# A change to a kernel

A Trainium2 kernel in raw Bass. Each change is traced through the code before it is run; then its result is given, and at the end why.

## The inputs

From the reference program:

~~~python
kernel_name = 'mk_prb_d2_jaxref_r8_3bb18f'
~~~

The reference program's inputs, by name, type and shape:

~~~text
L0_attn_x: float32 [8, 512, 128]
L0_attn_ddlerp_w: float32 [128, 128]
L0_attn_mix_r: float32 [128]
L0_attn_mix_k: float32 [128]
L0_attn_mix_v: float32 [128]
L0_attn_mix_g: float32 [128]
L0_attn_mix_w: float32 [128]
L0_attn_r_w: float32 [128, 128]
L0_attn_k_w: float32 [128, 128]
L0_attn_v_w: float32 [128, 128]
L0_attn_g_w: float32 [128, 128]
L0_attn_w_w: float32 [128, 128]
L0_attn_out_w: float32 [128, 128]
L0_attn_gn_weight: float32 [128]
L0_attn_gn_bias: float32 [128]
L0_ffn_w_qr: float32 [4, 128]
L0_ffn_w_kvr: float32 [4, 128]
L0_ffn_w_q: float32 [4, 512, 128]
L0_ffn_w_kv: float32 [4, 1024, 128]
L0_ffn_w_out: float32 [4, 128, 512]
L0_ffn_null_kv: float32 [2, 4, 8, 1, 64]
L0_ffn_null_token: float32 [1, 1, 128]
L1_attn_W_in: float32 [128, 136]
L1_attn_b_in: float32 [136]
L1_attn_W_g: float32 [136, 8]
L1_attn_b_g: float32 [8]
L1_attn_W_out: float32 [136, 128]
L1_attn_b_out: float32 [128]
L1_ffn_Wq: float32 [128, 2560]
L1_ffn_Wkv: float32 [128, 5120]
L1_ffn_Ws: float32 [128, 40]
L1_ffn_Wd: float32 [128, 40]
L1_ffn_Wo: float32 [64, 640]
~~~

## The kernel

This version passes the check below. Parts that the changes do not touch are left out, as marked.

~~~python
from contextlib import ExitStack
import concourse.bass as bass
from concourse import mybir
F32 = mybir.dt.float32
I32 = mybir.dt.int32
ALU = mybir.AluOpType
ACT = mybir.ActivationFunctionType
X = mybir.AxisListType.X
P = 128
B, T, D = 8, 512, 128
NT = T // P
LN_EPS = 1e-5
AH, ADH = 16, 8
GN_EPS = 0.00064
NPAIR = 4
G, NQ, NK = 4, 128, 64
H, DH = 8, 64
HP = H // 2
# ... lines 19 to 22 left out
E, TOPK = 5, 3
KINDS = 3
CW = H * DH
SCALE = DH ** -0.5
# ... lines 27 to 32 stand in the diff
        self.banks, self.filled_sem, self.freed = banks, filled, freed
        self.at = {name: n for n, (name, _) in enumerate(units)}
        self.reader = [reader for _, reader in units]
    def bank(self, name):
        return self.banks[self.at[name] % len(self.banks)]
    def filled(self, name):
        return self.filled_sem, self.at[name] + 1
    def _read(self, n):
        who = self.reader[n]
        return self.freed[who], sum(1 for r in self.reader[:n + 1] if r == who)
    def free_for(self, name):
        n = self.at[name] - len(self.banks)
        return self._read(n) if n >= 0 else None
    def free_sem(self, name):
        return self.freed[self.reader[self.at[name]]]
    def was_read(self, name):
        return self._read(self.at[name])
def chunk_kind(c):
    return c // (KINDS * E), c // E % KINDS, c % E
def l0_slots():
# ... lines 53 to 55 left out
    more = [[("kv", 1)], [("wsum", 0)], [("scan", 1)], [("prod", 1)], [("kv", 2)], [("wsum", 1)],
            [("scan", 2)], [("prod", 2)]]
# ... lines 58 to 64 stand in the diff
    for g in range(G):
        a.append([("vwe", g)] + more.get(4 * g, []))
        a.append([("o", g)] + ([("pt", g + 1)] if g + 1 < G else []) + more.get(4 * g + 1, []))
# ... lines 68 to 94 stand in the diff
    for s, w in zip(l1, weight):
        while k < len(l0) and k < done / total * len(l0) + 0.5:
# ... lines 97 to 103 left out
def layers(nc, x, ddw, mixes, projw, gnw, gnb, qkr, wqn, wkn, wvn, won, nkT, nvT, null_token,
           winT, winT8, wcat, wg, wg8, bin_, bin8, bg, wout, wout9, wqkv, wsd, wor, out):
    ctx = ExitStack()
    with ctx:
        def sb(name, shape, dt=F32):
            return ctx.enter_context(nc.sbuf_tensor(name, shape, dt))
# ... lines 110 to 116 stand in the diff
        r_d = nc.dram_tensor("r_scratch", (D, T), F32, kind="Internal").ap()
        ident = sb("ident", [P, P])
# ... lines 119 to 138 left out
        wor_s = sb("wor_s", [P, 3, D])
# ... lines 140 to 144 left out
        xTp = sb("xTp", [P, T + 1])
# ... lines 146 to 180 left out
        x1 = sb("x1", [P, NT, D])
# ... lines 182 to 185 left out
        wins = sb("wins", [P, NT * 2 * H * E])
        yg = sb("yg", [P, E * CW])
        qk = sb("qk", [P, 2, HP, T])
        vv = sb("vv", [P, NT, CW])
        pr = sb("pr", [P, 3, T])
        beat = pr[:, 1, 0:NT * 2 * H * (E - 1)]
        pt = sb("pt", [P, 2, NT, P])
        oo = sb("oo", [P, 2, CW])
        zT = sb("zT", [P, 3, P])
        nmax = sb("nmax", [P, NATT])
        den = sb("den", [P, NATT])
        rden = sb("rden", [P, NATT])
# ... lines 198 to 202 left out
        lw = sb("lw", [P, 4 * B])
        MAGIC = 0x5F3759DF
# ... lines 205 to 223 stand in the diff
        r_fill = ssem("r_fill"); r_act = ssem("r_act"); r_dve = ssem("r_dve")
        yT_fill = ssem("yT_fill"); yT_read = ssem("yT_read"); att_fill = ssem("att_fill")
# ... lines 226 to 230 left out
        sel_ready = ssem("sel_ready"); selT_ready = ssem("selT_ready")
        smt_done = ssem("smt_done"); sig_ready = ssem("sig_ready")
# ... lines 233 to 247 stand in the diff
        p_units += [(f"fold{k}", "act") for k in range(4 * G)]
        p_units += [("u", "act"), ("nvw", "act"), ("wf", "act"), ("ws9", "act"), ("wmisc", "dve")]
# ... lines 250 to 259 left out
        RB = Banks(bank[5:7], r_fill, {"act": r_act, "dve": r_dve}, r_units)
        NBK = bank[7]
# ... lines 262 to 284 stand in the diff
        stage["wv"] = vv[:, :, :].rearrange("p a b -> p (a b)").rearrange("p (g c f) -> p g c f", g=G, c=HP)
        stage["wo"] = yg[:, 0:2048].rearrange("p (g c f) -> p g c f", g=G, c=HP)
# ... lines 287 to 292 left out
        xt_ev = ax
# ... lines 294 to 341 left out
        def _(sp):
            sp.dma_start(qkr_s[:, :], qkr).then_inc(p_ldw, 16)
            for b in range(B):
                src, k = (xa, b) if b < 4 else (xb, b - 4)
# ... lines 346 to 360 left out
            for b in range(B):
                src, k = (xa, b) if b < 4 else (xb, b - 4)
                sp.wait_ge(p_xn, NT * (b + 1))
# ... lines 364 to 377 stand in the diff
                sp.sem_clear(range(lo_sem, hi_sem + 1))
                sp.sem_clear(it_end)
                sp.sem_inc(it_go, 1)
            next_step()
# ... lines 382 to 388 stand in the diff
                                 posT_d[one].rearrange("a p n -> (a p) n")).then_inc(ld_posT, 16)
# ... lines 390 to 398 stand in the diff
                                 two.unsqueeze(1).broadcast_to((AH, ADH, 2 * T))).then_inc(s[q % 2], 16)
                def l0_vre():
# ... lines 401 to 408 left out
                def l0_wsum(q):
                    if q + 2 < NPAIR:
                        sp.wait_ge(ot_done, q + 1)
# ... lines 412 to 433 stand in the diff
        def _(gp):
            gp.memset(ident[:, :], 0.0).then_inc(p_cst, 1)
# ... lines 436 to 445 left out
            gp.memset(dec[:, 0:1], 0.0).then_inc(p_cst, 1)
            gp.memset(st9[:, :], 1.0).then_inc(p_cst, 1)
# ... lines 448 to 454 stand in the diff
                    gp.wait_ge(*RB.was_read("k"))
                gp.wait_ge(vb_in[q % 2], 16 * (q // 2 + 1))
# ... lines 457 to 488 left out
            def l0_x1():
                gp.wait_ge(base_s, 2)
# ... lines 491 to 526 stand in the diff
                run(st, BODY)
# ... lines 528 to 530 left out
        def _(act):
            act.preload_act_table_set("exp_and_others")
# ... lines 533 to 539 stand in the diff
                act.wait_ge(*PB.filled(f"fold{k}"))
                g, which = k // 4, k % 4
                dst, scale = (A_s, SCALE) if which < 2 else (M_s, 1.0)
# ... lines 543 to 565 left out
            def l0_kwe():
                copy("k", RB, kf[:, :], RB.bank("k")[:, :])
                act.wait_ge(*RB.filled("w"))
                act.activation(dec[:, 1:T], RB.bank("w")[:, 1:T], ACT.Tanh, scale=0.5).then_inc(r_act, 1)
# ... lines 570 to 589 left out
                copy(f"o{g}", RB, ob[:, g, :], RB.bank(f"o{g}")[:, 0:D])
# ... lines 591 to 597 stand in the diff
                act.activation(sg[:, :], zg[:, :], ACT.Exp, scale=-1.0).then_inc(ex_s, 1)
                act.wait_ge(*YB.filled("gt"))
# ... lines 600 to 635 stand in the diff
                run(st, BODY)
# ... lines 637 to 639 left out
        def _(pe):
            def open_(banks, unit):
                f = banks.free_for(unit)
                if f is not None:
                    pe.wait_ge(*f)
                return banks.bank(unit)
# ... lines 646 to 651 left out
            for b in range(B):
                bk = open_(PB, f"xT{b}")
                pe.wait_ge(p_xn, NT * (b + 1))
                src, k = (xa, b) if b < 4 else (xb, b - 4)
# ... lines 656 to 694 left out
            for t in range(NT):
                mm = pe.transpose(LG[:, t * 64:(t + 1) * 64], cum[:, t * P:(t + 1) * P], ident[0:64, 0:64])
# ... lines 697 to 703 stand in the diff
                bk = open_(RB, "vrkw"[m])
# ... lines 705 to 795 left out
            def l0_scat():
# ... lines 797 to 799 left out
                for t in range(NT):
                    for g in range(G):
# ... lines 802 to 811 stand in the diff
                bk = open_(TB, "gates")
                pe.wait_ge(*TB.was_read("xT"))
# ... lines 814 to 819 left out
            def l1_chunk(n):
                if n < NCHUNK:
                    t, kind, e = chunk_kind(n)
# ... lines 823 to 895 stand in the diff
            with pe.Fori(0, B - 1) as i:
# ... lines 897 to 900 left out
        def _(dve):
# ... lines 902 to 906 left out
            for b in range(B):
                for k in range(2):
                    last = dve.tensor_copy(wr_pad[:, b, k * 32 + b * G:k * 32 + (b + 1) * G], qkr_s[:, k * G:(k + 1) * G])
            last.then_inc(p_blk, 1)
            dve.wait_ge(p_ldx, 16 * B)
            def batch(b):
                src, k = (xa, b) if b < 4 else (xb, b - 4)
                return src[:, k * T:(k + 1) * T]
            for b in range(B):
                for t in range(NT):
                    last = dve.bn_stats(stats[:, b * NT + t, :], batch(b)[:, t * D:(t + 1) * D])
# ... lines 918 to 989 left out
            def l0_kwe():
                dve.wait_ge(*RB.filled("k"))
                lerp(4)
# ... lines 993 to 1038 left out
            def l0_soft():
                dve.wait_ge(soft, 1)
                dve.wait_ge(*RB.was_read(f"s{G - 1}"))
# ... lines 1042 to 1047 stand in the diff
                   .then_inc(soft, 1)
            def l0_sums():
# ... lines 1050 to 1087 left out
            def l0_join():
# ... lines 1089 to 1091 left out
                dve.tensor_tensor(x3, RB.bank("scat")[:, :].rearrange("p (t d) -> p t d", t=NT),
                                  rcnt[:, :].unsqueeze(2).broadcast_to((P, NT, D)), ALU.mult).then_inc(r_dve, 1)
# ... lines 1094 to 1100 stand in the diff
                dve.wait_ge(ln_s, 1)
                for t in range(NT):
                    last = dve.bn_aggr(mv[:, t, :], stats[:, t, :])
                last.then_inc(ln_s, 1)
                dve.wait_ge(ln_s, 2)
                dve.tensor_scalar(lv[:, 0:NT], mv[:, 0:NT, 1], LN_EPS, None, ALU.add).then_inc(ln_s, 1)
                dve.wait_ge(ln_s, 3)
# ... lines 1108 to 1114 stand in the diff
            def l1_gates():
                dve.wait_ge(*TB.filled("gates"))
# ... lines 1117 to 1133 stand in the diff
                dve.tensor_scalar(sg[:, :], sg[:, :], 1.0, None, ALU.add).then_inc(rank_s, 1)
                dve.wait_ge(rank_s, n + 2)
# ... lines 1136 to 1138 left out
                m4 = wins[:, :].rearrange("p (t k n) -> p t k n", t=NT, k=2)
# ... lines 1140 to 1148 left out
                dve.scalar_tensor_tensor(out=inp, in0=YB.bank("si")[0:SD, :], scalar=bsi_s[:, 0:1], in1=inp,
                                         op0=ALU.add, op1=ALU.mult).then_inc(y_dve, 1)
                dve.wait_ge(sc_s, 2)
# ... lines 1152 to 1218 stand in the diff
            with dve.Fori(0, B - 1) as i:
                run(st, BODY)
                step_over(dve, i + 3)
            run(st, L1)
def kernel(**inputs):
# ... lines 1224 to 1258 left out
    for name, arr in laid.items():
        arr = np.ascontiguousarray(arr)
        arrays[f"in_{name}_dram"] = arr
        args.append(nc.dram_tensor(f"in_{name}_dram", arr.shape, _mybir.dt.from_np(arr.dtype), kind="ExternalInput").ap())
    args.append(nc.dram_tensor("out_0_dram", (B, T, D), F32, kind="ExternalOutput").ap())
# ... lines 1264 to 1266 left out
~~~

## The check

Each version is built for the chip and then run in the instruction-level simulator with its race detector on. The run must end, and the outputs must be finite and agree with the reference within bounds. A version can fail by a data race, a semaphore race, a deadlock, NaN or inf, wrong values, a read of memory that it has not written, or a refusal by the build. The simulator fills memory that was never written with NaN and refuses most reads of bytes that still belong to an earlier tile.

## Change 1, to the kernel above

~~~diff
--- before.py
+++ after.py
@@ -27,6 +27,12 @@
 NCHUNK = NT * KINDS * E
 NATT = NT * H
 Z_LO, Z_HI = -88.7, 16.6355
+G_LAG, Q_LAG, S_LAG, K_LAG = 1, 3, 2, 5
+PT_LAG, PV_LAG = 2, 3
+HALF = H // 2
+D_LAG = (PV_LAG + HALF, PV_LAG + H)
+M_LAG = (PV_LAG + HALF + 1, PV_LAG + H + 1)
+A_LAG, Z_LAG, F_LAG = 14, 15, 17
 N_LOADS = 18
 class Banks:
     def __init__(self, banks, filled, freed, units):
@@ -58,7 +64,8 @@
     for g in range(G):
         a.append([("axe", g)] + more[2 * g] + ([("se", g - 1)] if g else []))
         a.append([("s", g)] + ([("ax", g + 1)] if g + 1 < G else []) + more[2 * g + 1])
-    a += [[("se", G - 1), ("kv", 3)], [("soft",), ("wsum", 2), ("scan", 3)], [("exp",), ("prod", 3)],
+    a += [[("se", G - 1), ("kv", 3)], [("soft",), ("wsum", 2), ("scan", 3)], [("shift",), ("prod", 3)],
+          [("exp",)],
           [("sums",), ("wsum", 3)], [("norm",), ("gn1",)], [("ptn",), ("gnsq",)], [("ptne",), ("pt", 0), ("gn2",)],
           [("pte", 0), ("vw", 0)]]
     more = {0: [("gn3",)], 1: [("base",)], 4: [("yT",)], 5: [("yTe",)], 6: [("att",)]}
@@ -68,27 +75,22 @@
         a.append([("oe", g)] + ([("pte", g + 1)] if g + 1 < G else []) + more.get(4 * g + 2, []))
         if g + 1 < G:
             a.append([("vw", g + 1)] + more.get(4 * g + 3, []))
-    return a + [[("scat",)], [("join",)], [("x1",)]]
+    return a + [[("scat",)], [("join",)], [("x1",)], [("ln",)]]
 def l1_stages():
-    out = [("head",), ("gates",)]
-    out += [("chunk", c) for c in range(NCHUNK + 2)]
-    Z_LAG, F_LAG = 14, 15
-    for a in range(NATT + 2):
+    out = [("xT",), ("xTe",), ("gates",)] + [("rank", d) for d in range(1, E)] + [("sig",)]
+    out += [("chunk", c) for c in range(NCHUNK + K_LAG)]
+    for a in range(NATT - H + F_LAG + 1):
         out.append(("att", a))
-        for t in range(NT - 1):
+        for t in range(NT):
             if a == H * t + Z_LAG:
                 out.append(("z", t))
+            if a == H * t + Z_LAG + 1:
+                out.append(("ze", t))
             if a == H * t + F_LAG:
                 out.append(("fin", t))
-    for t in range(NT):
-        if H * t + Z_LAG > NATT + 1:
-            if ("z", t) not in out:
-                out.append(("z", t))
-        if ("fin", t) not in out and ("z", t) in out:
-            out.append(("fin", t))
     return out
 def spread(l1, l0):
-    cost = {"att": 1.8, "head": 3.0, "gates": 4.0, "fin": 1.0, "z": 1.0}
+    cost = {"att": 1.8, "gates": 2.0, "rank": 1.0, "sig": 2.0}
     out, k, done = [], 0, 0.0
     weight = [cost.get(s[0], 1.0) for s in l1]
     total = sum(weight)
@@ -110,7 +112,7 @@
         def sem(name):
             return ctx.enter_context(nc.semaphore(name))
         xn_d = nc.dram_tensor("xn_scratch", (B, P, NT * D), F32, kind="Internal").ap()
-        xT_d = nc.dram_tensor("xT_scratch", (B, P, T), F32, kind="Internal").ap()
+        xT_d = nc.dram_tensor("xT_scratch", (B + 1, P, T), F32, kind="Internal").ap()
         posT_d = nc.dram_tensor("posT_scratch", (B, P, NT * 2 * G), F32, kind="Internal").ap()
         pos_d = nc.dram_tensor("pos_scratch", (B, G * T), F32, kind="Internal").ap()
         v_d = nc.dram_tensor("v_scratch", (D, T), F32, kind="Internal").ap()
@@ -205,19 +207,19 @@
         bank = [ctx.enter_context(nc.psum_tensor(f"bank{k}", [P, 512], F32)) for k in range(8)]
         it_end = sem("it_end")
         it_go = sem("it_go")
+        out_sent = sem("out_sent")
         step_sems = []
         def ssem(name):
             s = sem(name)
             step_sems.append(s)
             return s
-        out_sent = ssem("out_sent")
         p_ld = ssem("p_ld"); p_ldx = ssem("p_ldx"); p_ldw = ssem("p_ldw"); p_cst = ssem("p_cst")
         p_bn = ssem("p_bn"); p_nt = ssem("p_nt"); p_xn = ssem("p_xn"); p_wr = ssem("p_wr")
         p_fill = ssem("p_fill"); p_act = ssem("p_act"); p_dve = ssem("p_dve")
         p_top = ssem("p_top"); p_pos = ssem("p_pos"); p_posT = ssem("p_posT"); p_zero = ssem("p_zero")
         p_blk = ssem("p_blk"); p_log = ssem("p_log"); p_st = [ssem(f"p_st{s}") for s in range(2)]; p_misc = ssem("p_misc")
         p_ld2 = ssem("p_ld2")
-        ld_x = ssem("ld_x"); ld_xn = ssem("ld_xn"); ld_xT = ssem("ld_xT")
+        ld_x = ssem("ld_x"); ld_xn = ssem("ld_xn"); x1_free = ssem("x1_free"); next_xT = ssem("next_xT")
         ld_posT = ssem("ld_posT"); ld_pos = ssem("ld_pos")
         dif_ready = ssem("dif_ready"); th_done = ssem("th_done"); e_done = ssem("e_done")
         af_ready = ssem("af_ready"); lerp_ready = ssem("lerp_ready")
@@ -233,15 +235,16 @@
         soft = ssem("soft"); e0_done = ssem("e0_done"); p0_ready = ssem("p0_ready")
         gn = ssem("gn"); sq_done = ssem("sq_done"); gnp = ssem("gnp"); y_ready = ssem("y_ready")
         cnt_s = ssem("cnt_s"); base_s = ssem("base_s"); join_s = ssem("join_s"); x1_new = ssem("x1_new")
-        x1_copied = ssem("x1_copied"); ln_s = ssem("ln_s"); xn2_ready = ssem("xn2_ready")
+        x1_copied = ssem("x1_copied"); ln_s = ssem("ln_s")
         t_fill = ssem("t_fill"); t_act = ssem("t_act"); t_dve = ssem("t_dve")
         y_fill = ssem("y_fill"); y_act = ssem("y_act"); y_dve = ssem("y_dve")
+        s_fill = ssem("s_fill"); s_act = ssem("s_act")
         o_dve = ssem("o_dve")
         ex_s = ssem("ex_s"); rank_s = ssem("rank_s"); gates_ready = ssem("gates_ready")
         sc_s = ssem("sc_s"); st_ready = ssem("st_ready")
-        v_add = ssem("v_add"); max_done = ssem("max_done"); rden_s = ssem("rden_s")
-        tr_part = ssem("tr_part"); z_read = ssem("z_read"); pv_done = ssem("pv_done")
-        zm_ready = ssem("zm_ready"); zt_done = ssem("zt_done"); fin_fill = ssem("fin_fill")
+        sum_add = ssem("sum_add"); max_done = ssem("max_done"); rden_s = ssem("rden_s")
+        tr_part = ssem("tr_part"); half_add = ssem("half_add"); pv_done = ssem("pv_done")
+        zm_ready = ssem("zm_ready"); zt_done = ssem("zt_done")
         lo_sem, hi_sem = step_sems[0].num, step_sems[-1].num
         assert [s.num for s in step_sems] == list(range(lo_sem, hi_sem + 1)), [s.num for s in step_sems]
         p_units = [(f"xT{b}", "act") for b in range(B)]
@@ -262,23 +265,32 @@
         t_units = [("xT", "act"), ("gates", "dve")]
         t_units += [(f"qk{u}", "act") for u in range(2 * NT)]
         for s in l1_stages():
-            if s[0] == "att" and 1 <= s[1] <= NATT:
-                t_units.append((f"pt{s[1] - 1}", "act" if s[1] % 2 else "dve"))
+            if s[0] == "att" and 0 <= s[1] - PT_LAG < NATT:
+                t_units.append((f"pt{s[1] - PT_LAG}", "act"))
             if s[0] == "z":
-                t_units.append((f"z{s[1]}", "fin"))
-        TB = Banks(bank[2:4], t_fill, {"act": t_act, "dve": t_dve, "fin": z_read}, t_units)
-        y_units = [("si", "dve"), ("gt", "act")]
-        y_units += [(f"y{c}", "dve") for c in range(NCHUNK)]
-        y_units += [(f"s{a}", "act") for a in range(NATT)]
-        YB = Banks(bank[0:2], y_fill, {"act": y_act, "dve": y_dve}, y_units)
-        OB = Banks(bank[4:5], pv_done, {"dve": o_dve}, [(f"o{t}", "dve") for t in range(NT)])
-        def qk_before(c):
-            return sum(1 for k in range(c) if chunk_kind(k)[1] < 2)
-        def v_before(c):
-            return sum(1 for k in range(c) if chunk_kind(k)[1] == 2)
-        def yg_slot(c):
-            s = qk_before(c) % 3 if chunk_kind(c)[1] < 2 else 3 + v_before(c) % 2
-            return yg[:, s * CW:(s + 1) * CW]
+                t_units.append((f"z{s[1]}", "act"))
+            if s[0] == "fin":
+                t_units.append((f"f{s[1]}", "dve"))
+        TB = Banks(bank[2:4], t_fill, {"act": t_act, "dve": t_dve}, t_units)
+        YB = Banks([bank[0], bank[1], bank[4]], y_fill, {"act": y_act, "dve": y_dve},
+                   [("si", "dve"), ("gt", "act")] + [(f"y{c}", "dve") for c in range(NCHUNK)])
+        SB = Banks(bank[0:2], s_fill, {"act": s_act}, [(f"s{a}", "act") for a in range(NATT)])
+        OBK = bank[4]
+        def q_before(c):
+            return sum(1 for k in range(c) if chunk_kind(k)[1] == 0)
+        def adds_before(c):
+            return sum(1 for k in range(c) if chunk_kind(k)[1] > 0 and chunk_kind(k)[2] > 0)
+        def gated(c):
+            t, kind, e = chunk_kind(c)
+            if kind == 0:
+                s = q_before(c) % 3
+                return yg[:, s * CW:(s + 1) * CW]
+            if e == 0:
+                return k_or_v_sum(t, kind)
+            s = adds_before(c) % 3
+            return pr[:, 2, :] if s == 2 else yg[:, (3 + s) * CW:(4 + s) * CW]
+        def k_or_v_sum(t, kind):
+            return oo[:, t % 2, :] if kind == 1 else vv[:, t, :]
         stage = {}
         stage["wq"] = qk[:, :, :, :].rearrange("p a b c -> p (a b c)")[:, 0:2048].rearrange("p (g c f) -> p g c f", g=G, c=HP)
         stage["wk"] = qk[:, :, :, :].rearrange("p a b c -> p (a b c)")[:, 2048:4096].rearrange("p (g c f) -> p g c f", g=G, c=HP)
@@ -364,14 +376,18 @@
                 sp.dma_start(xn_d[b], src[:, k * T:(k + 1) * T]).then_inc(p_wr, 16)
                 sp.wait_ge(p_act, PB.was_read(f"xT{b}")[1])
                 sp.dma_start(xT_d[b], xt_ev[:, b % 2, :]).then_inc(p_st[b % 2], 16)
+                if b == 0:
+                    sp.dma_start(xT_d[B], xt_ev[:, 0, :]).then_inc(p_st[0], 16)
             sp.wait_ge(p_pos, 1)
             sp.dma_start(pos_d.rearrange("b (g t) -> (b g) t", g=G), cum[0:B * G, :]).then_inc(p_wr, 16)
             sp.wait_ge(p_pos, 2)
             sp.dma_start(posT_d.rearrange("b p n -> p b n"),
                          posTb.rearrange("p b t k g -> p b (t k g)")).then_inc(p_wr, 16)
             sp.wait_ge(p_wr, 16 * (B + 2))
-            for s in p_st:
-                sp.wait_ge(s, 16 * B // 2)
+            sp.wait_ge(p_st[0], 16 * (B // 2 + 1))
+            sp.wait_ge(p_st[1], 16 * B // 2)
+            sp.dma_start(xTp[:, 1:T + 1], xT_d[0]).then_inc(next_xT, 16)
+            sp.wait_ge(next_xT, 16)
             sp.wait_ge(p_ld2, 16 * len(loads2))
             def next_step():
                 sp.wait_ge(it_end, 4)
@@ -382,7 +398,6 @@
             def stages_of(l0_b, l1_b):
                 def l0_load():
                     one = bass.ds(l0_b, 1)
-                    sp.dma_start(xTp[:, 1:T + 1], xT_d[one].rearrange("a p t -> (a p) t")).then_inc(ld_xT, 16)
                     sp.dma_start(xn[:, :, :].rearrange("p t d -> p (t d)"),
                                  xn_d[one].rearrange("a p t -> (a p) t")).then_inc(ld_xn, 16)
                     sp.dma_start(posT[:, :, :, :].rearrange("p t k g -> p (t k g)"),
@@ -390,9 +405,14 @@
                     sp.dma_start(selT[:, :, :].rearrange("p g t -> p (g t)"),
                                  pos_d[one].broadcast_to((P, G * T))).then_inc(ld_pos, 16)
                     if l1_b is not None:
+                        x1_frees()
                         sp.wait_ge(x1_copied, 1)
-                        sp.wait_ge(xn2_ready, NT)
                     sp.dma_start(xr[:, :, :], x[one].rearrange("a (t p) d -> p (a t) d", p=P)).then_inc(ld_x, 16)
+                def l0_kwe():
+                    sp.wait_ge(af_ready, 2)
+                    sp.wait_ge(dif_ready, 1)
+                    sp.wait_ge(*RB.filled("dd"))
+                    sp.dma_start(xTp[:, 1:T + 1], xT_d[bass.ds(l0_b + 1, 1)].rearrange("a p t -> (a p) t")).then_inc(next_xT, 16)
                 def pair(dst, src, q, s):
                     two = src.rearrange("(h q j) t -> q h (j t)", q=NPAIR, j=2)[q]
                     sp.dma_start(dst[:, q % 2, :, :].rearrange("p j t -> p (j t)"),
@@ -412,22 +432,29 @@
                         pair(vb, v_d, q + 2, vb_in)
                         pair(rb, r_d, q + 2, rb_in)
                 def l1_store():
-                    sp.wait_ge(*TB.was_read(f"z{NT - 1}"))
+                    sp.wait_ge(*TB.was_read(f"f{NT - 1}"))
                     sp.dma_start(out[bass.ds(l1_b, 1)].rearrange("a (t p) d -> p (a t) d", p=P),
                                  x1[:, :, :]).then_inc(out_sent, 16)
-                return l0_load, {("l0", "vre"): l0_vre, ("l0", "wsum"): l0_wsum}, l1_store
+                return l0_load, {("l0", "vre"): l0_vre, ("l0", "kwe"): l0_kwe, ("l0", "wsum"): l0_wsum}, l1_store
+            def x1_frees():
+                sp.wait_ge(out_sent, 16)
+                sp.sem_clear(out_sent)
+                sp.sem_inc(x1_free, 1)
             load, st, _ = stages_of(0, None)
             load()
             run(st, L0)
+            sp.wait_ge(next_xT, 16)
             next_step()
+            sp.sem_inc(out_sent, 16)
             with sp.Fori(0, B - 1) as i:
                 load, st, store = stages_of(i + 1, i)
                 load()
                 run(st, BODY)
                 store()
-                sp.wait_ge(out_sent, 16)
+                sp.wait_ge(next_xT, 16)
                 next_step()
             _, st, store = stages_of(None, B - 1)
+            x1_frees()
             store()
             sp.wait_ge(out_sent, 16)
         @block.gpsimd
@@ -448,7 +475,6 @@
             gp.memset(onesr, 1.0).then_inc(p_cst, 1)
             step_over(gp, 1)
             def l0_dd():
-                gp.wait_ge(ld_xT, 16)
                 gp.tensor_tensor(dif[:, :], xTp[:, 1:T + 1], xTp[:, 0:T], ALU.subtract).then_inc(dif_ready, 1)
             def l0_kv(q):
                 if q == 0:
@@ -491,36 +517,36 @@
                 gp.wait_ge(join_s, 1)
                 gp.tensor_tensor(xr[:, :, :].rearrange("p t d -> p (t d)"),
                                  xr[:, :, :].rearrange("p t d -> p (t d)"), xq[:, :], ALU.add).then_inc(x1_new, 1)
-            def l1_head():
+            def l1_xT():
+                gp.wait_ge(x1_free, 1)
                 gp.tensor_copy(x1[:, :, :], xr[:, :, :]).then_inc(x1_copied, 1)
             def l1_chunk(n):
-                c = n - 1
+                c = n - S_LAG
                 if not 0 <= c < NCHUNK:
                     return
                 t, kind, e = chunk_kind(c)
-                if kind == 2 and e > 0:
-                    m = v_before(c) - t - 1
+                if kind > 0 and e > 0:
                     gp.wait_ge(y_dve, YB.was_read(f"y{c}")[1])
-                    if m > 0:
-                        gp.wait_ge(v_add, m)
-                    gp.tensor_tensor(vv[:, t, :], vv[:, t, :], yg_slot(c), ALU.add).then_inc(v_add, 1)
+                    if e > 1:
+                        gp.wait_ge(sum_add, adds_before(c))
+                    dst = k_or_v_sum(t, kind)
+                    gp.tensor_tensor(dst, dst, gated(c), ALU.add).then_inc(sum_add, 1)
             def l1_att(a):
-                if a >= H + 1 and (a - H - 1) % H == 0:
-                    t = (a - H - 1) // H
-                    gp.wait_ge(*OB.was_read(f"o{t}"))
-                    if t > 0:
-                        gp.wait_ge(*TB.filled(f"z{t - 1}"))
-                    o4 = oo[:, t % 2, :].rearrange("p (h d) -> p h d", h=H)
-                    m4 = wins[:, :].rearrange("p (t k h e) -> p t k h e", t=NT, k=2, h=H)[:, t, 1, :, :]
-                    for half in range(2):
-                        hs = slice(half * 4, half * 4 + 4)
+                for half in range(2):
+                    t, r = divmod(a - M_LAG[half], H)
+                    if r == 0 and 0 <= t < NT:
+                        gp.wait_ge(o_dve, 2 * t + half + 1)
+                        if t > 0 and half == 0:
+                            gp.wait_ge(*TB.filled(f"z{t - 1}"))
+                        hs = slice(half * HALF, (half + 1) * HALF)
+                        m4 = wins[:, :].rearrange("p (t k h e) -> p t k h e", t=NT, k=2, h=H)[:, t, 1, hs, :]
                         gp.tensor_tensor(
                             yg[:, :].rearrange("p (h e d) -> p h e d", h=H, e=E)[:, hs],
-                            o4[:, hs].unsqueeze(2).broadcast_to((P, 4, E, DH)),
-                            m4[:, hs].unsqueeze(3).broadcast_to((P, 4, E, DH)), ALU.mult).then_inc(zm_ready, 1)
+                            oo[:, t % 2, :].rearrange("p (h d) -> p h d", h=H)[:, hs].unsqueeze(2).broadcast_to((P, HALF, E, DH)),
+                            m4.unsqueeze(3).broadcast_to((P, HALF, E, DH)), ALU.mult).then_inc(zm_ready, 1)
             st = {("l0", "dd"): l0_dd, ("l0", "kv"): l0_kv, ("l0", "prod"): l0_prod, ("l0", "norm"): l0_norm,
                   ("l0", "gnsq"): l0_gnsq, ("l0", "gn3"): l0_gn3, ("l0", "base"): l0_base, ("l0", "x1"): l0_x1,
-                  ("l1", "head"): l1_head, ("l1", "chunk"): l1_chunk, ("l1", "att"): l1_att}
+                  ("l1", "xT"): l1_xT, ("l1", "chunk"): l1_chunk, ("l1", "att"): l1_att}
             run(st, L0)
             step_over(gp, 2)
             with gp.Fori(0, B - 1) as i:
@@ -533,7 +559,7 @@
             for b in range(B):
                 act.wait_ge(*PB.filled(f"xT{b}"))
                 if b >= 2:
-                    act.wait_ge(p_st[b % 2], 16 * (b // 2))
+                    act.wait_ge(p_st[b % 2], 16 * (b // 2 + (b % 2 == 0)))
                     act.wait_ge(p_log, b - 1)
                 act.activation(xt_ev[:, b % 2, :], PB.bank(f"xT{b}")[:, :], ACT.Copy).then_inc(p_act, 1)
             for k in range(4 * G):
@@ -591,7 +617,7 @@
             def l0_yTe():
                 act.wait_ge(yT_fill, 1)
                 act.activation(lp[:, 1, :], NBK[:, :], ACT.Copy).then_inc(yT_read, 1)
-            def l1_head():
+            def l1_xTe():
                 copy("xT", TB, x2T[:, :], TB.bank("xT")[:, :])
             def l1_gates():
                 act.wait_ge(*TB.was_read("gates"))
@@ -600,36 +626,36 @@
                 act.activation(xn2[0:SD, :, :].rearrange("p a b -> p (a b)"), YB.bank("gt")[0:SD, :], ACT.Tanh,
                                bias=bgt_s[:, 0:1], scale=0.5).then_inc(y_act, 1)
             def l1_chunk(n):
-                c = n - 2
-                if 0 <= c < NCHUNK:
-                    t, kind, e = chunk_kind(c)
-                    if kind < 2 and e == E - 1:
+                for kind, lag in enumerate((Q_LAG, K_LAG)):
+                    c = n - lag
+                    if 0 <= c < NCHUNK and chunk_kind(c)[1:] == (kind, E - 1):
+                        t = chunk_kind(c)[0]
                         copy(f"qk{2 * t + kind}", TB, qk[:, kind, :, t * P:(t + 1) * P],
                              TB.bank(f"qk{2 * t + kind}")[:, :].rearrange("p (c n) -> p c n", c=HP))
             def l1_att(a):
                 if a < NATT:
                     act.wait_ge(max_done, a + 1)
+                    if a == 2:
+                        act.wait_ge(sum_add, adds_before(NCHUNK))
                     if a >= 3:
                         act.wait_ge(*TB.filled(f"pt{a - 3}"))
-                    act.activation(pr[:, a % 3, :], YB.bank(f"s{a}")[:, :], ACT.Exp, bias=nmax[:, a:a + 1],
-                                   accum_out=den[:, a:a + 1]).then_inc(y_act, 1)
-                n = a - 1
-                if 0 <= n < NATT and TB.reader[TB.at[f"pt{n}"]] == "act":
+                    act.activation(pr[:, a % 3, :], SB.bank(f"s{a}")[:, :], ACT.Exp, bias=nmax[:, a:a + 1],
+                                   accum_out=den[:, a:a + 1]).then_inc(s_act, 1)
+                n = a - PT_LAG
+                if 0 <= n < NATT:
                     if n >= 2:
                         act.wait_ge(pv_done, n - 1)
                     copy(f"pt{n}", TB, pt[:, n % 2, :, :].rearrange("p a b -> p (a b)"), TB.bank(f"pt{n}")[:, :])
-            def l1_z(t):
+            def l1_ze(t):
                 act.wait_ge(*TB.filled(f"z{t}"))
-                if t > 0:
-                    act.wait_ge(fin_fill, t)
                 act.activation(zT[:, 0:2, :].rearrange("p a b -> p (a b)"), TB.bank(f"z{t}")[:, 0:2 * P],
                                ACT.Copy).then_inc(zt_done, 1)
-                act.activation(zT[0:DH, 2, :], TB.bank(f"z{t}")[0:DH, 2 * P:3 * P], ACT.Copy).then_inc(zt_done, 1)
+                act.activation(zT[0:DH, 2, :], TB.bank(f"z{t}")[0:DH, 2 * P:3 * P], ACT.Copy).then_inc(t_act, 1)
             st = {("l0", "tanh"): l0_tanh, ("l0", "vre"): l0_vre, ("l0", "kwe"): l0_kwe, ("l0", "ge"): l0_ge,
                   ("l0", "gqe"): l0_gqe, ("l0", "gke"): l0_gke, ("l0", "smalle"): l0_smalle, ("l0", "axe"): l0_axe,
                   ("l0", "exp"): l0_exp, ("l0", "ptne"): l0_ptne, ("l0", "pte"): l0_pte, ("l0", "oe"): l0_oe,
-                  ("l0", "yTe"): l0_yTe, ("l1", "head"): l1_head, ("l1", "gates"): l1_gates,
-                  ("l1", "chunk"): l1_chunk, ("l1", "att"): l1_att, ("l1", "z"): l1_z}
+                  ("l0", "yTe"): l0_yTe, ("l1", "xTe"): l1_xTe, ("l1", "gates"): l1_gates,
+                  ("l1", "chunk"): l1_chunk, ("l1", "att"): l1_att, ("l1", "ze"): l1_ze}
             run(st, L0)
             step_over(act, 2)
             with act.Fori(0, B - 1) as i:
@@ -697,7 +723,6 @@
             mm.then_inc(p_posT, 1)
             step_over(pe, 1)
             def l0_dd():
-                pe.wait_ge(ld_xT, 16)
                 bk = open_(RB, "dd")
                 pe.matmul(bk[:, :], ddw_s[:, :], xTp[:, 0:T], start=True, stop=True).then_inc(r_fill, 1)
             def project(m):
@@ -802,10 +827,9 @@
                         mm = pe.matmul(bk[:, t * P:(t + 1) * P], selT[:, g, t * P:(t + 1) * P], ob[:, g, :],
                                        start=(g == 0), stop=(g == G - 1))
                 mm.then_inc(r_fill, 1)
-            def l1_head():
+            def l1_xT():
                 bk = open_(TB, "xT")
                 for t in range(NT):
-                    pe.wait_ge(xn2_ready, t + 1)
                     mm = pe.transpose(bk[:, t * P:(t + 1) * P], xn2[:, t, :], ident[:, :])
                 mm.then_inc(t_fill, 1)
             def l1_gates():
@@ -823,73 +847,82 @@
                     bk = open_(YB, f"y{n}")
                     pe.matmul(bk[:, :], x2T[:, t * P:(t + 1) * P], wqkv_s[:, kind, e, :], start=True, stop=True)\
                       .then_inc(y_fill, 1)
-                c = n - 2
-                if 0 <= c < NCHUNK:
-                    t, kind, e = chunk_kind(c)
-                    if kind < 2:
-                        u = f"qk{2 * t + kind}"
-                        bk = open_(TB, u) if e == 0 else TB.bank(u)
-                        pe.wait_ge(y_dve, YB.was_read(f"y{c}")[1])
-                        src = yg_slot(c)
-                        for p_ in range(HP):
-                            mm = pe.matmul(bk[:, p_ * P:(p_ + 1) * P], src[:, p_ * P:(p_ + 1) * P], ident[:, :],
-                                           is_transpose=True, start=(e == 0 and p_ == 0), stop=(e == E - 1),
-                                           skip_group_check=True)
-                        mm.then_inc(t_fill if e == E - 1 else tr_part, 1)
+                c = n - Q_LAG
+                if 0 <= c < NCHUNK and chunk_kind(c)[1] == 0:
+                    t, _, e = chunk_kind(c)
+                    u = f"qk{2 * t}"
+                    bk = open_(TB, u) if e == 0 else TB.bank(u)
+                    pe.wait_ge(y_dve, YB.was_read(f"y{c}")[1])
+                    src = gated(c)
+                    for p_ in range(HP):
+                        mm = pe.matmul(bk[:, p_ * P:(p_ + 1) * P], src[:, p_ * P:(p_ + 1) * P], ident[:, :],
+                                       is_transpose=True, start=(e == 0 and p_ == 0), stop=(e == E - 1),
+                                       skip_group_check=True)
+                    mm.then_inc(t_fill if e == E - 1 else tr_part, 1)
+                c = n - K_LAG
+                if 0 <= c < NCHUNK and chunk_kind(c)[1:] == (1, E - 1):
+                    t = chunk_kind(c)[0]
+                    bk = open_(TB, f"qk{2 * t + 1}")
+                    pe.wait_ge(sum_add, adds_before(c + 1))
+                    for p_ in range(HP):
+                        mm = pe.transpose(bk[:, p_ * P:(p_ + 1) * P], k_or_v_sum(t, 1)[:, p_ * P:(p_ + 1) * P], ident[:, :])
+                    mm.then_inc(t_fill, 1)
             def l1_att(a):
                 if a < NATT:
                     t, h = a // H, a % H
                     hs = slice((h % 2) * DH, (h % 2) * DH + DH)
-                    bk = open_(YB, f"s{a}")
+                    bk = open_(SB, f"s{a}")
                     if a == 0:
                         pe.wait_ge(*TB.was_read(f"qk{2 * NT - 1}"))
+                        pe.wait_ge(*YB.was_read(f"y{NCHUNK - 1}"))
                     pe.matmul(bk[:, :], qk[hs, 0, h // 2, t * P:(t + 1) * P], qk[hs, 1, h // 2, :], start=True, stop=True)\
-                      .then_inc(y_fill, 1)
-                n = a - 1
+                      .then_inc(s_fill, 1)
+                n = a - PT_LAG
                 if 0 <= n < NATT:
                     bk = open_(TB, f"pt{n}")
-                    pe.wait_ge(*YB.was_read(f"s{n}"))
+                    pe.wait_ge(*SB.was_read(f"s{n}"))
                     for c in range(NT):
                         mm = pe.transpose(bk[:, c * P:(c + 1) * P], pr[:, n % 3, c * P:(c + 1) * P], ident[:, :])
                     mm.then_inc(t_fill, 1)
-                n = a - 2
+                n = a - PV_LAG
                 if 0 <= n < NATT:
                     t, h = n // H, n % H
-                    bk = open_(OB, f"o{t}") if h == 0 else OB.bank(f"o{t}")
                     if n == 0:
-                        pe.wait_ge(v_add, NT * (E - 1))
+                        pe.wait_ge(sum_add, adds_before(NCHUNK))
+                    if t > 0 and h % HALF == 0:
+                        pe.wait_ge(o_dve, 2 * (t - 1) + h // HALF + 1)
                     pe.wait_ge(*TB.was_read(f"pt{n}"))
                     for c in range(NT):
-                        mm = pe.matmul(bk[:, h * DH:(h + 1) * DH], pt[:, n % 2, c, :], vv[:, c, h * DH:(h + 1) * DH],
+                        mm = pe.matmul(OBK[:, h * DH:(h + 1) * DH], pt[:, n % 2, c, :], vv[:, c, h * DH:(h + 1) * DH],
                                        start=(c == 0), stop=(c == NT - 1))
                     mm.then_inc(pv_done, 1)
             def l1_z(t):
                 bk = open_(TB, f"z{t}")
-                for h in range(H):
-                    if h % 4 == 0:
-                        pe.wait_ge(zm_ready, 2 * t + h // 4 + 1)
+                pe.wait_ge(half_add, t + 1)
+                for h in range(HALF):
                     for c in range(3):
                         w = min(P, E * DH - c * P)
                         k = h * E * DH + c * P
                         mm = pe.matmul(bk[0:w, c * P:(c + 1) * P], yg[:, k:k + w], ident[:, :], is_transpose=True,
-                                       start=(h == 0 and c == 0), stop=(h == H - 1), skip_group_check=True)
+                                       start=(h == 0 and c == 0), stop=(h == HALF - 1), skip_group_check=True)
                 mm.then_inc(t_fill, 1)
             def l1_fin(t):
-                bk = TB.bank(f"z{t}")[:, 3 * P:4 * P]
-                pe.wait_ge(zt_done, 2 * t + 2)
+                bk = open_(TB, f"f{t}")[:, 0:D]
                 ts = slice(t * P, (t + 1) * P)
                 if t == 0:
                     pe.wait_ge(st_ready, 1)
                 pe.matmul(bk, x2T[:, ts], wfold_s[:, :], start=True, stop=False)
                 pe.matmul(bk, st9[:, ts], ws9_s[:, :], start=False, stop=False)
+                pe.wait_ge(zt_done, t + 1)
+                pe.wait_ge(*TB.was_read(f"z{t}"))
                 pe.matmul(bk, zT[:, 0, :], wor_s[:, 0, :], start=False, stop=False)
                 pe.matmul(bk, zT[:, 1, :], wor_s[:, 1, :], start=False, stop=False)
-                pe.matmul(bk, zT[0:DH, 2, :], wor_s[0:DH, 2, :], start=False, stop=True).then_inc(fin_fill, 1)
+                pe.matmul(bk, zT[0:DH, 2, :], wor_s[0:DH, 2, :], start=False, stop=True).then_inc(t_fill, 1)
             st = {("l0", "dd"): l0_dd, ("l0", "vr"): l0_vr, ("l0", "kw"): l0_kw, ("l0", "g"): l0_g, ("l0", "gq"): l0_gq,
                   ("l0", "gk"): l0_gk, ("l0", "small"): l0_small, ("l0", "ax"): l0_ax, ("l0", "s"): l0_s,
                   ("l0", "wsum"): l0_wsum, ("l0", "yT"): l0_yT, ("l0", "att"): l0_att, ("l0", "ptn"): l0_ptn,
                   ("l0", "pt"): l0_pt, ("l0", "vw"): l0_vw, ("l0", "o"): l0_o, ("l0", "scat"): l0_scat,
-                  ("l1", "head"): l1_head, ("l1", "gates"): l1_gates, ("l1", "chunk"): l1_chunk,
+                  ("l1", "xT"): l1_xT, ("l1", "gates"): l1_gates, ("l1", "chunk"): l1_chunk,
                   ("l1", "att"): l1_att, ("l1", "z"): l1_z, ("l1", "fin"): l1_fin}
             run(st, L0)
             step_over(pe, 2)
@@ -1042,6 +1075,7 @@
                 dve.tensor_reduce(hmax[:, :], skeys, X, ALU.max).then_inc(soft, 1)
                 dve.wait_ge(soft, 2)
                 dve.tensor_tensor(hmax[:, :], hmax[:, :], snull, ALU.max).then_inc(soft, 1)
+            def l0_shift():
                 dve.wait_ge(soft, 3)
                 dve.tensor_tensor(snull, snull, hmax[:, :], ALU.subtract).then_inc(soft, 1)
                 dve.tensor_tensor(skeys, skeys, hmax[:, :].unsqueeze(2).broadcast_to((P, G * H, NK)), ALU.subtract)\
@@ -1094,7 +1128,8 @@
                 dve.wait_ge(*RB.was_read("scat"))
                 dve.wait_ge(att_fill, 1)
                 dve.tensor_tensor(xq[:, :], xq[:, :], NBK[:, :], ALU.add).then_inc(join_s, 1)
-            def l1_head():
+            def l0_ln():
+                dve.wait_ge(x1_new, 1)
                 for t in range(NT):
                     last = dve.bn_stats(stats[:, t, :], xr[:, t, :])
                 last.then_inc(ln_s, 1)
@@ -1108,7 +1143,7 @@
                 newton(dve, ly, lv, lw, NT, ln_s, 3)
                 for t in range(NT):
                     dve.tensor_scalar(xn2[:, t, :], xr[:, t, :], mv[:, t, 0:1], ly[:, t:t + 1],
-                                      ALU.subtract, ALU.mult).then_inc(xn2_ready, 1)
+                                      ALU.subtract, ALU.mult)
             NG = NT * 2 * H
             z3 = zg[:, :].rearrange("p (n e) -> p n e", e=E)
             w3 = wins[:, :].rearrange("p (n e) -> p n e", e=E)
@@ -1117,17 +1152,18 @@
                 dve.tensor_scalar(zg[:, :], TB.bank("gates")[:, 0:NG * E], Z_HI, Z_LO, ALU.min, ALU.max).then_inc(t_dve, 1)
                 dve.tensor_copy(w3, rank0[:, :].unsqueeze(1).broadcast_to((P, NG, E))).then_inc(rank_s, 1)
                 dve.wait_ge(*TB.was_read("gates"))
-                n = 1
-                for d in range(1, E):
-                    b3 = beat[:, 0:NG * (E - d)].rearrange("p (n e) -> p n e", e=E - d)
-                    if d > 1:
-                        dve.wait_ge(rank_s, n)
-                    dve.tensor_tensor(b3, z3[:, :, 0:E - d], z3[:, :, d:E], ALU.is_ge).then_inc(rank_s, 1)
-                    dve.wait_ge(rank_s, n + 1)
-                    dve.tensor_tensor(w3[:, :, 0:E - d], w3[:, :, 0:E - d], b3, ALU.add).then_inc(rank_s, 1)
-                    dve.wait_ge(rank_s, n + 2)
-                    dve.tensor_tensor(w3[:, :, d:E], w3[:, :, d:E], b3, ALU.subtract).then_inc(rank_s, 1)
-                    n += 3
+            def l1_rank(d):
+                n = 1 + 3 * (d - 1)
+                b3 = beat[:, 0:NG * (E - d)].rearrange("p (n e) -> p n e", e=E - d)
+                if d > 1:
+                    dve.wait_ge(rank_s, n)
+                dve.tensor_tensor(b3, z3[:, :, 0:E - d], z3[:, :, d:E], ALU.is_ge).then_inc(rank_s, 1)
+                dve.wait_ge(rank_s, n + 1)
+                dve.tensor_tensor(w3[:, :, 0:E - d], w3[:, :, 0:E - d], b3, ALU.add).then_inc(rank_s, 1)
+                dve.wait_ge(rank_s, n + 2)
+                dve.tensor_tensor(w3[:, :, d:E], w3[:, :, d:E], b3, ALU.subtract).then_inc(rank_s, 1)
+            def l1_sig():
+                n = 1 + 3 * (E - 1)
                 dve.wait_ge(rank_s, n)
                 dve.tensor_scalar(wins[:, :], wins[:, :], E - TOPK - 0.5, None, ALU.is_gt).then_inc(rank_s, 1)
                 dve.wait_ge(ex_s, 1)
@@ -1152,67 +1188,67 @@
                 dve.wait_ge(*YB.was_read("si"))
                 dve.tensor_tensor_scan(st9[0:SD, :], gate, inp, 0.0, ALU.mult, ALU.add).then_inc(st_ready, 1)
                 dve.wait_ge(gates_ready, 2)
+                dve.wait_ge(st_ready, 1)
             g5 = sg[:, :].rearrange("p (t k h e) -> p t k h e", t=NT, k=2, h=H)
             def l1_chunk(n):
-                c = n - 1
+                c = n - G_LAG
                 if not 0 <= c < NCHUNK:
                     return
                 t, kind, e = chunk_kind(c)
-                dst = vv[:, t, :] if kind == 2 and e == 0 else yg_slot(c)
-                if kind < 2:
-                    old = [k for k in range(c) if chunk_kind(k)[1] < 2]
+                if kind == 0:
+                    old = [k for k in range(c) if chunk_kind(k)[1] == 0]
                     if len(old) >= 3:
-                        o = old[-3]
-                        ot, ok, oe = chunk_kind(o)
+                        ot, _, oe = chunk_kind(old[-3])
                         if oe == E - 1:
-                            dve.wait_ge(*TB.filled(f"qk{2 * ot + ok}"))
+                            dve.wait_ge(*TB.filled(f"qk{2 * ot}"))
                         else:
                             dve.wait_ge(tr_part, sum(1 for k in old[:-2] if chunk_kind(k)[2] < E - 1))
-                elif e > 0:
-                    same = [k for k in range(c) if chunk_kind(k)[1] == 2 and chunk_kind(k)[2] > 0
-                            and v_before(k) % 2 == v_before(c) % 2]
-                    if same:
-                        dve.wait_ge(v_add, sum(1 for k in range(same[-1] + 1)
-                                               if chunk_kind(k)[1] == 2 and chunk_kind(k)[2] > 0))
+                elif e == 0:
+                    if kind == 1 and t >= 2:
+                        dve.wait_ge(*TB.filled(f"qk{2 * (t - 2) + 1}"))
+                elif adds_before(c) >= 3:
+                    dve.wait_ge(sum_add, adds_before(c) - 2)
                 dve.wait_ge(*YB.filled(f"y{c}"))
-                dve.tensor_tensor(dst.rearrange("p (h d) -> p h d", h=H),
+                dve.tensor_tensor(gated(c).rearrange("p (h d) -> p h d", h=H),
                                   YB.bank(f"y{c}")[:, :].rearrange("p (h d) -> p h d", h=H),
                                   g5[:, t, 1 if kind == 0 else 0, :, e].unsqueeze(2).broadcast_to((P, H, DH)),
                                   ALU.mult).then_inc(y_dve, 1)
             def l1_att(a):
                 if a < NATT:
-                    dve.wait_ge(*YB.filled(f"s{a}"))
-                    dve.tensor_reduce(nmax[:, a:a + 1], YB.bank(f"s{a}")[:, :], X, ALU.max, negate=True)\
+                    dve.wait_ge(*SB.filled(f"s{a}"))
+                    dve.tensor_reduce(nmax[:, a:a + 1], SB.bank(f"s{a}")[:, :], X, ALU.max, negate=True)\
                        .then_inc(max_done, 1)
-                n = a - 1
-                if 0 <= n < NATT and TB.reader[TB.at[f"pt{n}"]] == "dve":
-                    if n >= 2:
-                        dve.wait_ge(pv_done, n - 1)
-                    dve.wait_ge(*TB.filled(f"pt{n}"))
-                    dve.tensor_copy(pt[:, n % 2, :, :].rearrange("p a b -> p (a b)"), TB.bank(f"pt{n}")[:, :])\
-                       .then_inc(t_dve, 1)
-                if a >= H + 1 and (a - H - 1) % H == 0:
-                    t = (a - H - 1) // H
-                    hs = slice(t * H, (t + 1) * H)
-                    dve.wait_ge(*YB.was_read(f"s{H * t + H - 1}"))
-                    dve.reciprocal(rden[:, hs], den[:, hs]).then_inc(rden_s, 1)
-                    dve.wait_ge(rden_s, t + 1)
-                    if t >= 2:
-                        dve.wait_ge(zm_ready, 2 * (t - 1))
-                    dve.wait_ge(pv_done, H * (t + 1))
-                    dve.tensor_tensor(oo[:, t % 2, :].rearrange("p (h d) -> p h d", h=H),
-                                      OB.bank(f"o{t}")[:, :].rearrange("p (h d) -> p h d", h=H),
-                                      rden[:, hs].unsqueeze(2).broadcast_to((P, H, DH)), ALU.mult).then_inc(o_dve, 1)
+                for half in range(2):
+                    t, r = divmod(a - D_LAG[half], H)
+                    if r == 0 and 0 <= t < NT:
+                        first, last = H * t + half * HALF, H * t + (half + 1) * HALF
+                        dve.wait_ge(*SB.was_read(f"s{last - 1}"))
+                        dve.reciprocal(rden[:, first:last], den[:, first:last]).then_inc(rden_s, 1)
+                        dve.wait_ge(rden_s, 2 * t + half + 1)
+                        if t >= 2:
+                            dve.wait_ge(zm_ready, 2 * (t - 2) + half + 1)
+                        dve.wait_ge(pv_done, last)
+                        cols = slice(half * HALF * DH, (half + 1) * HALF * DH)
+                        dve.tensor_tensor(oo[:, t % 2, cols].rearrange("p (h d) -> p h d", h=HALF),
+                                          OBK[:, cols].rearrange("p (h d) -> p h d", h=HALF),
+                                          rden[:, first:last].unsqueeze(2).broadcast_to((P, HALF, DH)), ALU.mult)\
+                           .then_inc(o_dve, 1)
+                t, r = divmod(a - A_LAG, H)
+                if r == 0 and 0 <= t < NT:
+                    n = HALF * E * DH
+                    dve.wait_ge(zm_ready, 2 * t + 2)
+                    dve.tensor_tensor(yg[:, 0:n], yg[:, 0:n], yg[:, n:2 * n], ALU.add).then_inc(half_add, 1)
             def l1_fin(t):
-                dve.wait_ge(fin_fill, t + 1)
+                dve.wait_ge(*TB.filled(f"f{t}"))
                 if t == 0:
                     dve.wait_ge(x1_copied, 1)
-                dve.tensor_tensor(x1[:, t, :], x1[:, t, :], TB.bank(f"z{t}")[:, 3 * P:4 * P], ALU.add).then_inc(z_read, 1)
+                dve.tensor_tensor(x1[:, t, :], x1[:, t, :], TB.bank(f"f{t}")[:, 0:D], ALU.add).then_inc(t_dve, 1)
             st = {("l0", "lerp"): l0_lerp, ("l0", "vre"): l0_vre, ("l0", "kwe"): l0_kwe, ("l0", "ge"): l0_ge,
                   ("l0", "selq"): l0_selq, ("l0", "gqe"): l0_gqe, ("l0", "gke"): l0_gke, ("l0", "scan"): l0_scan,
                   ("l0", "smalle"): l0_smalle, ("l0", "se"): l0_se, ("l0", "soft"): l0_soft, ("l0", "sums"): l0_sums,
                   ("l0", "vwe"): l0_vwe, ("l0", "gn1"): l0_gn1, ("l0", "gn2"): l0_gn2, ("l0", "join"): l0_join,
-                  ("l1", "head"): l1_head, ("l1", "gates"): l1_gates, ("l1", "chunk"): l1_chunk,
+                  ("l0", "shift"): l0_shift, ("l0", "ln"): l0_ln,
+                  ("l1", "gates"): l1_gates, ("l1", "rank"): l1_rank, ("l1", "sig"): l1_sig, ("l1", "chunk"): l1_chunk,
                   ("l1", "att"): l1_att, ("l1", "fin"): l1_fin}
             run(st, L0)
             step_over(dve, 2)
~~~

### Trace

1. Hunks in order.
- Lag constants replace literals; `l0_slots` adds `shift` and `ln`. `l1_stages` gets `xT`, `xTe`, `rank`, `sig`, `ze`.
- `xT_d` grows to B+1. `out_sent` leaves the step semaphores; `x1_free`, `next_xT`, `s_fill`, `s_act`, `sum_add`, `half_add` come in.
- PSUM: `YB` takes banks 0, 1, 4, `SB` banks 0 and 1, `OBK` is bank 4, and `TB` (banks 2 and 3) gains `f{t}`.
- `gated` and `k_or_v_sum` place gated products and sums in `oo`, `vv`, `yg`, `pr[:, 2]`, the sums in `oo` and `vv`.
- SP: duplicate store to `xT_d[B]`, prefetch of `xTp` in `l0_kwe`, late wait on `out_sent`.
- GpSimd: sums for K and V, products by halves. ACT: all `pt` copies, `ze`. PE: K transposed once, lagged PV, half-size `z`. DVE: `ln` in layer 0, `OBK` read by halves, half add.

2. Prologue stores. `p_st[0]` now gets b=0, the copy, b=2, 4, 6: 5*16 = 80, matching `16 * (B // 2 + 1)`. ACT at b=2 waits 16*(1+1)=32, at b=4 48, at b=6 64; odd b=3 waits 16. Each sum needs every DMA issued so far on that semaphore, so no partial counts stand in. Closed.

3. Does the prefetch of `xTp` overwrite live data? SP waits `af_ready` 2, `dif_ready` 1 and `RB.filled("dd")`. `dif` and `dd` are the two printed readers, and both are covered. The bodies of the lerps are left out, so whether one reads `xTp` later cannot be told. Indices: first load takes `xT_d[1]`, the last trip (l0_b=7) takes `xT_d[8]`, which exists and was written. `sp.wait_ge(next_xT, 16)` before `next_step()` lets `l0_dd` drop its wait.

4. `out_sent` across steps. It is created before `step_sems`, so the range clear skips it. Trip 0: `sp.sem_inc(out_sent, 16)`, then wait 16, clear, `x1_free` 1. Trip 1: the 16 comes from the store of trip 0. After the loop `x1_frees()` takes trip 6's store, and the last store is waited for itself. GpSimd waits `x1_free` before writing `x1`; SP waits `x1_copied` before loading `xr`. GpSimd needs nothing of SP's later work for that copy, so no cycle.

5. `xn2` lost `xn2_ready`. DVE writes it in `ln`, the last slot; PE reads it in `xT` of the next step, past `step_over`. The body of `step_over` is left out, but the old `l1_head` on DVE read `xr`, written by GpSimd in the previous step, with only that barrier between. `ln` itself waits `x1_new` 1. Within a body `xn2` serves the gates earlier; `dve.wait_ge(st_ready, 1)` at the end of `sig` puts the scan before it.

6. Chunk phase. Adds use three slots; the fourth add (`adds_before`=3) waits `sum_add` 1, i.e. the slot's old reader is done. Add e=1 follows `YB.was_read(y{c})`, which on the in-order DVE also covers e=0's write. K of t=2 writes `oo[:, 0]` after `TB.filled(qk1)`. K's last transpose waits `adds_before(c + 1)`: for c=9 that is 4. Exp at a=2 writes `pr[:, 2]` after all adds. These hold.

7. Do `SB` and `OBK` take over banks still used by `YB`? PE at a=0 waits `YB.was_read(y59)`, DVE's last read. ACT's `gt` read was waited on earlier, when its bank was reopened. PV begins later on PE. Ordered.

8. `TB` order near z0: pt13, z0 (a=15), pt14 (a=16), pt15, f0 (a=17), pt16. pt15 needs z0 read, done by `ze` at a=16. f0 needs pt14 read, done at ACT a=16. pt17 needs f0 read, done by DVE `fin` at a=17. The last a is 32-8+17=41, which is 24+17, so f3 exists. No cycle.

9. Products. GpSimd halves for t=0 run at a=8 and a=12, DVE adds 1280 columns at a=14 after `zm_ready` 2, PE's z waits `half_add` 1 at a=15. For t=1 GpSimd waits `TB.filled(z0)` at a=16, which implies both the add and the transposes. `oo` for t=2 waits `zm_ready` 1 and then 2, by half. Closed.

10. `OBK` by halves. DVE at a=7 (`D_LAG[0]` = 3+4) waits `pv_done` 4 and reads `OBK[:, 0:256]`. PE at a=7 issues PV for n=4, writing `OBK[:, 256:320]`, the same bank 4 and all four quadrants. Does anything hold PE back? `if t > 0 and h % HALF == 0:` is false for t=0. The remaining waits are `TB.was_read(pt4)`, made by ACT at a=6, which needs `max_done` 7 only. DVE's read comes after its reduction of s7, so nothing orders n=4 with it.

11. Could a later chain order them indirectly? n=5 at a=8 needs pt5, copied by ACT at a=7 after `max_done` 8, still ahead of DVE's `OBK` read. n=6 needs `max_done` 9, whose reduction sits behind the read on DVE; from there it is ordered. So n=4 and n=5 can meet the read.

12. Does it recur? For t=1, n=8 waits `o_dve` 1, the read of the first half of t=0, while DVE at a=11 reads columns 256:512 of the same bank after `pv_done` 8. PE's n=8 writes columns 0:64 at a=11. Again unordered. The columns are disjoint, so bytes do not clash and the values stay right; `start` clears only written bits after earlier groups have ended. But the Trainium skill's PSUM page says a TensorE write and a VectorE read in one bank and quadrant collide even at disjoint columns, and tells to guard by bank. The old `OB` unit made the whole bank change hands.

13. Weighing: semaphores, slots and values trace through, with no deadlock found. The fault is the access to bank 4 by PE and DVE with no order between them, first for n=4 against the first half read, repeated per half tile. The forecast is a PSUM bank conflict. The remaining doubt is whether the detector judges by bank or only by bytes; by bytes alone, the version would be expected to pass.

Verdict before the run: it fails with a data race (chance of passing: 42 in 100).

### Result

The version failed with a data race.

~~~text
PsumBankConflict: PSUM bank conflict (core 0): DVE READ(bank4) and the earlier PE WRITE(bank4) both use PSUM bank 4, partitions 0-31, and nothing orders them: the earlier instruction is PE instruction #628 and engine DVE is only synchronized with PE instructions through #620.
Prior Instruction I-2090 :  PE Matmult out=[dt.float32@bank4_set+256:[[512, 128], [1, 64]]] in=[dt.float32@vv_set+1792:[[2048, 128], [1, 64]], dt.float32@pt_set+384:[[1024, 128], [1, 128]]] start_tensor_calc=False stop_tensor_calc=True tile_size=(128, 128) tile_position=(0, 0)  update:S[pv_done]++1
Current Instruction I-4143 : DVE TensorTensor wait:S[pv_done]>=4 out=[dt.float32@oo_set:[[1024, 128], [1, 256]]] in=[dt.float32@bank4_set:[[512, 128], [1, 256]], dt.float32@rden_set:[[32, 128], [1, 4], [0, 64]]] op=AluOpType.mult  update:S[o_dve]++1
~~~

## Trying a fix

Step 10 found it: PE #628 is PV n=4 at bank4+256, while DVE's `pv_done` 4 read covers PE only through #620. Each half must await DVE's previous half read. Step 8 misjudged another hazard: ACT copies pt14 before z0, opposite to `t_units`, freeing z0 early; mended too.

~~~diff
--- before.py
+++ after.py
@@ -269,8 +269,8 @@
                 t_units.append((f"pt{s[1] - PT_LAG}", "act"))
             if s[0] == "z":
-                t_units.append((f"z{s[1]}", "act"))
+                t_units.append((f"z{s[1]}", "ze"))
             if s[0] == "fin":
                 t_units.append((f"f{s[1]}", "dve"))
-        TB = Banks(bank[2:4], t_fill, {"act": t_act, "dve": t_dve}, t_units)
+        TB = Banks(bank[2:4], t_fill, {"act": t_act, "dve": t_dve, "ze": zt_done}, t_units)
         YB = Banks([bank[0], bank[1], bank[4]], y_fill, {"act": y_act, "dve": y_dve},
                    [("si", "dve"), ("gt", "act")] + [(f"y{c}", "dve") for c in range(NCHUNK)])
@@ -650,6 +650,6 @@
                 act.wait_ge(*TB.filled(f"z{t}"))
                 act.activation(zT[:, 0:2, :].rearrange("p a b -> p (a b)"), TB.bank(f"z{t}")[:, 0:2 * P],
-                               ACT.Copy).then_inc(zt_done, 1)
-                act.activation(zT[0:DH, 2, :], TB.bank(f"z{t}")[0:DH, 2 * P:3 * P], ACT.Copy).then_inc(t_act, 1)
+                               ACT.Copy)
+                act.activation(zT[0:DH, 2, :], TB.bank(f"z{t}")[0:DH, 2 * P:3 * P], ACT.Copy).then_inc(zt_done, 1)
             st = {("l0", "tanh"): l0_tanh, ("l0", "vre"): l0_vre, ("l0", "kwe"): l0_kwe, ("l0", "ge"): l0_ge,
                   ("l0", "gqe"): l0_gqe, ("l0", "gke"): l0_gke, ("l0", "smalle"): l0_smalle, ("l0", "axe"): l0_axe,
@@ -890,6 +890,6 @@
                     if n == 0:
                         pe.wait_ge(sum_add, adds_before(NCHUNK))
-                    if t > 0 and h % HALF == 0:
-                        pe.wait_ge(o_dve, 2 * (t - 1) + h // HALF + 1)
+                    if n > 0 and h % HALF == 0:
+                        pe.wait_ge(o_dve, 2 * t + h // HALF)
                     pe.wait_ge(*TB.was_read(f"pt{n}"))
                     for c in range(NT):
~~~

PV n=4 now waits `o_dve` 1, n=8 waits 2, n=12 waits 3, so bank 4 changes hands at every half. DVE's read at a=7 needs PE only through s7 and n=3, both issued earlier, so no cycle appears. Counting z reads on `zt_done`, raised by the second copy alone, makes pt15 wait for `ze` whatever ACT's order. The remaining risk is a later hidden fault, likely around the `xTp` prefetch or `step_over`, whose bodies are partly left out. Chance of passing: 82 in 100.

The patched version passed the check.

The run confirms that the conflict is gone with both halves kept; nothing was run on a chip. The patch cures it, giving up the overlap of n=4 and later half starts with DVE's reads. The z edits were never tested alone, and their premise rests partly on `copy`, whose body is left out. They make `l1_fin` wait twice for one count. The prefetch's "bodies are partly left out" is false: SP's `l0_kwe` is printed; the lerps are not.

## Why change 1 failed

A PSUM bank and quadrant is shared as a whole: a TensorE write must be ordered with a VectorE read even at disjoint columns. The rule is the detector's and that of the Trainium skill's PSUM page, by which a chip would raise an error where the two overlap in time, and colliding readers mostly get wrong data. Before the change one `OB` unit per tile, opened at `h == 0`, kept them ordered.

The trace in hindsight. The forecast of a bank conflict was right, and step 10 decided it.

Step 10's "needs `max_done` 7 only" is false: at a=6 ACT also waits `TB.filled("pt3")` and, through `act.wait_ge(pv_done, n - 1)`, `pv_done` 3. Neither depends on DVE's read, so the finding stands.

Step 12's "the values stay right" is false for a chip on which the two accesses overlap in time. Its second pair, n=8 against the other half, is real by the code, though no message showed it; the patched version orders it with `o_dve` 2.

The result settles step 13's doubt: the detector judges by bank. Steps 3 and 5 rested partly on left-out lines.

Step 8's "pt15 needs z0 read, done by `ze` at a=16" is false by the printed lines, if `copy` counts on `t_act` as its unit's reader says (likely, since its body is left out). `t_units` lists z0 before pt14, but ACT copies pt14 in att 16 before `ze` reads z0. pt15's `open_` could then pass on pt14's count with z0 unread. Step 13's claim that the slots trace through falls with it. No run shows this hazard by itself; the patched version counts z reads apart.

To carry over. When one engine's read of a PSUM bank is split by columns so that TensorE can go on writing the other columns, check that every write to that bank is ordered with each read, by bank and quadrant and not by column, the first tile included.
